# A change to a kernel

A Trainium2 kernel in raw Bass. Each change is traced through the code before it is run; then its result is given, and at the end why.

## The inputs

The reference program's inputs, by name, type and shape:

~~~text
x: float32 [12500, 32]
src: int32 [400000]
dst: int32 [400000]
edge_attr_16: float32 [400000, 16]
edge_attr_32: float32 [400000, 32]
L0_gnn_w1a: float32 [48, 96]
L0_gnn_b1a: float32 [96]
L0_gnn_w1b: float32 [96, 96]
L0_gnn_b1b: float32 [96]
L0_gnn_w2a: float32 [128, 48]
L0_gnn_b2a: float32 [48]
L0_gnn_w2b: float32 [48, 32]
L0_gnn_b2b: float32 [32]
L1_gnn_eps: float32 [1]
~~~

## The kernel

This version passes the check below. Parts that the changes do not touch are left out, as marked.

~~~python
from collections import namedtuple
from contextlib import ExitStack
import concourse.bass as bass
from concourse import mybir
P = 128
WINDOW = 48
WINDOW_SHARE_BITS = 16
WINDOW_SHARE = -(-(1 << WINDOW_SHARE_BITS) // WINDOW)
TILES = 5
CHUNK = TILES * P
SLOTS = 5
ROW_PAD = SLOTS
# ... lines 13 to 24 left out
Pick = namedtuple("Pick", "slot tile row place")
# ... lines 26 to 28 left out
LAYER_PICKS = ((tuple(pick for pick in PICK_TABLE if pick.tile == TILES - 1),) * 2,
               (PICK_TABLE, PICK_TABLE))
BATCH_SLOTS = ((0, 1), (2, 3), (4,))
BATCH_OF_SLOT = (0, 0, 1, 1, 2)
Turn = namedtuple("Turn", "half offset")
def number(turn):
    return 2 * turn.half + turn.offset
def odd(turn):
    return turn.offset % 2
def step_on(turn, steps):
    return Turn(turn.half, turn.offset + steps)
def before(turn, even_count, odd_count):
    passed = even_count * ((turn.offset + 1) // 2) + odd_count * (turn.offset // 2)
    return (even_count + odd_count) * turn.half + passed
# ... lines 43 to 46 left out
def since(homes, n):
    count = len(homes)
    for back in range(1, count + 1):
        if homes[(n - back) % count] == homes[n]:
            return back
def gnn_kernel(nc, x, src_cols, src_picks, dst_cols, dst_rows, edge16, edge32, w1a, b1a, w1b_t, b1b,
# ... lines 53 to 62 left out
    ITERS = CHUNKS // SLOTS
# ... lines 64 to 100 left out
    with ExitStack() as ctx:
# ... lines 102 to 143 left out
        def index(k, parity):
            return indices[:, parity, k, :]
        edges = sb("edges", [P, 2 * SLOTS, TILES * D])
        def slots_of(parity):
            return slice(parity * SLOTS, (parity + 1) * SLOTS)
        def edge_r(k, parity):
            return edges[:, parity * SLOTS + k, :].rearrange("p (t d) -> p t d", d=D)
        def edge_t(k, parity):
            return edges[:, parity * SLOTS + k, 0:P]
# ... lines 153 to 157 left out
        bank = [ctx.enter_context(nc.psum_tensor(f"bank{k}", [P, PSUM_COLS], F32)) for k in range(8)]
# ... lines 159 to 176 left out
        owners_in = [[sem("owners_in0")], [sem(f"owners_in1_{parity}") for parity in range(2)]]
# ... lines 178 to 194 left out
        def move_rows(engine, to, of, done):
            for rows in SPLIT_ROWS:
                engine.dma_start(to(rows), of(rows)).then_inc(done, 16)
        ROWS_MOVED = 16 * len(SPLIT_ROWS)
        def rows_of_batch(picks, b):
            rows = [pick.row for pick in picks if pick.slot in BATCH_SLOTS[b]]
            return slice(min(rows), max(rows) + 1)
        def load_owners(i, into, done):
            nc.sync.dma_start(into[:, :, :],
                              owner_rows[bass.ds(i, 1), :, :].rearrange("o r e -> (o r) e").partition_broadcast(P)
                              ).then_inc(done, 16)
# ... lines 206 to 291 left out
        def prepare(scope):
# ... lines 293 to 336 left out
            def copy_projected(copy, on, g, done):
# ... lines 338 to 340 left out
                copy(projected[0:NP, g % ROW_SLOTS, :, :],
                     bank[2 + g % 2][0:NP, 0:GROUP * H1].rearrange("p (j n) -> p j n", n=H1)).then_inc(done, 1)
            with nc.Block() as block:
                @block.sync
                def _(sp):
# ... lines 346 to 360 left out
                    for g in range(GROUPS):
                        done, count = moved(g)
                        sp.wait_ge(done, count)
# ... lines 364 to 454 left out
                def _(pe):
# ... lines 456 to 464 left out
                    for g in range(GROUPS):
# ... lines 466 to 470 left out
                        if g >= 2:
                            done, count = moved(g - 2)
                            pe.wait_ge(done, count)
# ... lines 474 to 481 left out
                        if g == TURN_CODES_AFTER - 1:
                            pe.wait_ge(codes_ready, 1)
                            for pick in sorted(PICK_TABLE, key=lambda pick: pick.row):
                                first = pick.row < FIRST_CODES
                                to = bank[6] if first else bank[7]
                                column = (pick.row if first else pick.row - FIRST_CODES) * P
                                turn_codes = nc.tensor.transpose(to[0:ITERS, column:column + P],
                                                                 codes[:, :, pick.place], ident[:, :])
                                if pick.row in (FIRST_CODES - 1, PICK_ROWS - 1):
                                    turn_codes.then_inc(codes_turned, 1)
                @block.vector
                def _(dve):
# ... lines 494 to 528 left out
                    def place():
# ... lines 530 to 544 left out
                    for step in range(LN_STEPS):
                        ahead = step + LEAD
                        for n, g in enumerate(groups_of(step)):
# ... lines 548 to 564 left out
                            if step == CODE_STEP + 1 and n == 2:
                                place()
# ... lines 567 to 572 left out
        def sum_near_windows(layer, scope):
            width, row, table = (SUMS, H1, projected_rows) if layer == 0 else (2 * D, D, hidden_rows)
            edge_in = sem(f"edge_in{layer}")
            gather_in = gathers_in[layer]
            multiplied = sem("multiplied") if layer == 0 else None
            added = sem(f"added{layer}")
            indexed = sem(f"indexed{layer}")
            laid_out = sem(f"laid_out{layer}")
            rectified = sem(f"rectified{layer}")
            hot = sem(f"hot{layer}")
            windows = sem(f"windows{layer}")
            summed = sem(f"summed{layer}")
            picks = LAYER_PICKS[layer]
            PICKS = [len(some) for some in picks]
            ROUND = sum(PICKS)
            NBATCHES = len(BATCH_SLOTS)
            squares_up = sem(f"squares_up{layer}")
            owners_hot = [sem(f"owners_hot{layer}_{b}") for b in range(NBATCHES)]
            pieces_summed = sem(f"pieces_summed{layer}")
            halves_summed = sem(f"halves_summed{layer}")
            pieces_placed = sem(f"pieces_placed{layer}")
            picked = sem(f"picked{layer}")
            picks_turned = sem("picks_turned") if layer == 0 else None
            picks_copied = sem("picks_copied") if layer == 0 else None
# ... lines 597 to 606 left out
            if layer:
# ... lines 608 to 610 left out
                rows_masked = sem("rows_masked")
                rows_split = sem("rows_split")
# ... lines 613 to 630 left out
            def owners_of(turn):
                return owner_homes[odd(turn) if layer else 0]
            def wait_for_owners(act, turn):
                if layer == 0:
                    act.wait_ge(owners_in[0][0], 16 * number(turn) + 16)
                else:
                    act.wait_ge(owners_in[1][odd(turn)], 16 * (turn.half + turn.offset // 2) + 16)
            placed_halves = placed_flat.rearrange("p (s f b) -> p s f b", s=2, f=D)
            placed_rows = [placed_halves[:, half, :, :] for half in range(2)]
            def batch_hot(b, parity):
                first = PIECES * P * sum(pick.slot < BATCH_SLOTS[b][0] for pick in picks[1])
                rows = rows_of_batch(picks[parity], b)
                return owner_hot[0:NP, first:first + PIECES * P * (rows.stop - rows.start)]
            def pick_hot(pick, j, parity):
                b = BATCH_OF_SLOT[pick.slot]
                hots = batch_hot(b, parity).rearrange("p (j s e) -> p j s e", j=PIECES, e=P)
                return hots[:, j, pick.row - rows_of_batch(picks[parity], b).start, :]
            if layer == 0:
                LOOK, SELECT = 3, 3
                edge_home = [k % 3 for k in range(SLOTS)]
                pick_home = [5 + n % 2 for n in range(ROUND)]
                wide_home = [0, 1, 2, 0, 1] * 2
            else:
                LOOK, SELECT = 2, 1
                pick_home = [0, 1, 2, 5, 6, 7, 0, 1, 2, 5, 6, 7, 2, 5]
            window_banks = (3, 4)
            summands = width if layer == 0 else SUMMANDS
            def summand(k, t):
                return message[k][:, t, 0:width] if layer == 0 else message_parts[:, k, t, :]
            def window_home(k, turn):
                return window_banks[(odd(turn) + k) % 2]
            placed_home = [n % 2 for n in range(ROUND)]
            ramp = {home: bank[home][:, PSUM_COLS - WINDOW:PSUM_COLS] for home in window_banks}
            GEN_STEP = (0, 1, 3) if layer == 0 else (0, 2, 4)
            piece_order = [PIECES - 1, *range(PIECES - 1)]
            products_of_a_pick = [(j, part) for j in piece_order for part in (part_high, part_low)]
            def picks_of(k, turn):
                return [n for n, pick in enumerate(picks[odd(turn)]) if pick.slot == k]
            def tiles_in(k, parity):
# ... lines 670 to 675 stand in the diff
                return slice(part * BLOCKS // OUT_PARTS, (part + 1) * BLOCKS // OUT_PARTS)
            def picks_ahead(k, turn):
                if layer == 0:
                    return sum(pick.slot < k - 1 for pick in picks[odd(turn)]) - (k == 0)
                return sum(pick.slot < k for pick in picks[odd(turn)])
            def at(turn, k):
                return step_on(turn, k // SLOTS), k % SLOTS
            FIRST, BEFORE_LAST, LAST = Turn(0, 0), Turn(0, ITERS - 2), Turn(0, ITERS - 1)
            HALVES = (ITERS - 1) // 2
            with nc.Block(no_gpsimd_drain=True) as block:
                @block.sync
                def _(sp):
                    def exchange_bounds():
                        sp.wait_ge(bounds_ready, 2)
                        sp.dma_start(base_line, low[0:ITERS, :]).then_inc(bounds_out, 16)
                        sp.dma_start(base_rows, low_i[0:ITERS, :]).then_inc(bounds_out, 16)
                        sp.dma_start(far_rows, far_n[0:ITERS, :]).then_inc(bounds_out, 16)
                        sp.wait_ge(bounds_out, 48)
                        sp.dma_start(base_all[:, :], base_line.rearrange("i s -> (i s)").partition_broadcast(P)
                                     ).then_inc(bounds_in, 16)
                        sp.dma_start(bases[:, :], base_rows.rearrange("i s -> (i s)").unsqueeze(0)
                                     ).then_inc(bounds_in, 16)
                        sp.dma_start(fars[:, :], far_rows.rearrange("i s -> (i s)").unsqueeze(0)
                                     ).then_inc(bounds_in, 16)
                    if layer == 0:
                        sp.dma_start(edges[0:EDGE_ROWS, slots_of(0), 0:P],
                                     edge16[0:SLOTS, :, :].rearrange("k d e -> d k e")).then_inc(edge_in, 16)
                    else:
                        sp.dma_start(edges[:, slots_of(0), :],
                                     edge32[0:SLOTS, :, :, :].rearrange("k p t d -> p k (t d)")).then_inc(edge_in, 16)
                    if layer == 0:
                        sp.wait_ge(owners_out, ROWS_MOVED)
                        load_owners(0, owner_in, owners_in[0][0])
                    else:
                        sp.wait_ge(hidden_read, 1)
                        load_owners(1, owners_of(Turn(0, 1)), owners_in[1][1])
                    if layer == 0:
                        sp.dma_start(destinations[:, :, :], dst_cols).then_inc(destinations_in, 16)
                        exchange_bounds()
                        sp.dma_start(eps_col[:, :], eps.partition_broadcast(P)).then_inc(late_weights_in, 16)
                        sp.dma_start(bias_self[:, :], b2a.partition_broadcast(P)).then_inc(late_weights_in, 16)
                        for j in range(2):
                            sp.dma_start(w_out[j * R_PAD:j * R_PAD + H2, j, :], w2b).then_inc(late_weights_in, 16)
                            sp.dma_start(w_out[j * R_PAD + H2:j * R_PAD + H2C, j, :],
                                         b2b.unsqueeze(0)).then_inc(late_weights_in, 16)
                    if layer == 0:
                        with sp.Fori(0, ITERS - 1) as i:
                            sp.wait_ge(squares_up, NBATCHES * i + NBATCHES)
                            load_owners(i + 1, owner_in, owners_in[0][0])
                    else:
                        def load_second_next(turn):
                            i = number(turn)
                            sp.wait_ge(squares_up, NBATCHES * i + NBATCHES)
                            load_owners(i + 2, owners_of(turn), owners_in[1][odd(turn)])
                        with sp.Fori(0, HALVES - 1) as half:
                            load_second_next(Turn(half, 0))
                            load_second_next(Turn(half, 1))
                        load_second_next(Turn(0, ITERS - 3))
                    if layer:
                        for part in range(OUT_PARTS):
                            sp.wait_ge(joined, (part + 1) * BATCHES // OUT_PARTS)
                            move_rows(sp, lambda rows: out_view[rows, out_blocks(part), :],
                                      lambda rows: nodes[rows, out_blocks(part), :], stored)
                        sp.wait_ge(stored, ROWS_MOVED * OUT_PARTS)
# ... lines 740 to 749 stand in the diff
                            if t == tiles_in(k, odd(turn)) // 2 and not first:
                                pool.wait_ge(halves_summed, picks_before(turn) + (picks_ahead(k, turn) + 1))
                                pool.sem_inc(opened, 1)
                            pool.indirect_dma_start(
                                gathered_rows(k, row)[:, t, :], None, table,
                                bass.IndirectOffsetOnAxis(ap=index(k, odd(turn))[:, t:t + 1], axis=0)
                            ).then_inc(gather_in[k], 16)
                    for k in range(SLOTS):
                        gathers(k, FIRST, first=True)
                    with pool.Fori(0, HALVES) as half:
                        for offset in (1, 2):
                            for k in range(SLOTS):
# ... lines 762 to 771 stand in the diff
                                bank[pick_home[home]][:, 0:PITCH * D].rearrange(
                                    "p (f b) -> p f b", b=PITCH)[:, :, 0:rows.shape[2]],
                                pick_hot(pick, j, odd(turn)), rows,
                                start=(m == 0), stop=(m == len(products_of_a_pick) - 1))
# ... lines 776 to 799 stand in the diff
                                                    start=(t == 0), stop=(t == TILES - 1))
                        last.then_inc(windows, 1)
                    def chunks(turn, first=False, last=False):
                        for k in range(SLOTS):
                            if not (last and k + LOOK >= SLOTS):
                                later, slot = at(turn, k + LOOK)
                                for n in picks_of(slot, later):
                                    sum_pieces(n, later)
                            if layer == 0 and not (last and k + 1 >= SLOTS):
                                later, slot = at(turn, k + 1)
                                edge_products(slot, later)
                            if layer == 0 and not (last and k + 2 >= SLOTS):
                                later, slot = at(turn, k + 2)
                                for n in picks_of(slot, later):
                                    turn_pick(n, later)
                            if not (first and k == 0):
                                earlier, slot = at(turn, k - 1)
                                scatter(slot, earlier)
                    pe.sem_inc(windows, SLOTS)
                    pe.wait_ge(ramps_ready, (layer + 1) * len(ramp))
                    pe.sem_inc(pieces_summed, ROUND)
                    if layer == 0:
                        pe.sem_inc(multiplied, SLOTS)
                        pe.sem_inc(picks_turned, ROUND)
                        pe.wait_ge(mean_weights_in, 16 * N_MEAN_WEIGHTS)
                        nc.tensor.matmul(bank[window_banks[1]][0:SUMS, 0:H2], w1b_ext_t[0:H1, :], w2a_low[0:H1, :],
# ... lines 826 to 836 stand in the diff
                    with pe.Fori(0, HALVES - 1) as half:
                        chunks(Turn(half, 1))
                        chunks(Turn(half, 2))
                    chunks(BEFORE_LAST)
                    chunks(LAST, last=True)
                    scatter(SLOTS - 1, LAST)
                    if layer:
                        pe.wait_ge(summed, SLOTS * ITERS + SLOTS)
                        for q in range(BATCHES):
                            if q >= len(bank):
                                pe.wait_ge(joined, q - len(bank) + 1)
                            for j in range(BATCH):
                                last = nc.tensor.transpose(bank[q % len(bank)][0:NP, j * P:(j + 1) * P],
                                                           sums[:, q * BATCH + j:N:BLOCKS], ident[:, :])
                            last.then_inc(turned, 1)
                @block.scalar
                def _(act):
# ... lines 854 to 861 stand in the diff
                        for j in range(PIECES):
                            last = nc.scalar.activation(hots[:, j, :], rows, ACT.Square,
                                                        bias=minus_piece[0:NP, j:j + 1], scale=1.0)
                        last.then_inc(squares_up, 1)
                        act.wait_ge(squares_up, NBATCHES * i + (b + 1))
# ... lines 867 to 888 stand in the diff
                                                 ACT.Relu).then_inc(rectified, 1)
                    def load_edges(turn):
                        i, slots = number(turn), slots_of(odd(turn))
                        if layer == 0:
                            act.dma_start(edges[0:EDGE_ROWS, slots, 0:P],
                                          edge16[bass.ds(SLOTS * i, SLOTS), :, :].rearrange("k d e -> d k e")
                                          ).then_inc(edge_in, 16)
                        else:
                            act.dma_start(edges[:, slots, :],
                                          edge32[bass.ds(SLOTS * i, SLOTS), :, :, :].rearrange("k p t d -> p k (t d)")
                                          ).then_inc(edge_in, 16)
                    def chunks(turn, last=False):
                        for k in range(SLOTS):
                            rectify(k, turn)
                            if k == 0 and not last:
                                load_edges(step_on(turn, 1))
                            if layer == 0 and not (last and k + 2 >= SLOTS):
                                later, slot = at(turn, k + 2)
                                for n in picks_of(slot, later):
                                    copy_pick(n, later)
                            if not last:
                                for b in range(NBATCHES):
                                    if GEN_STEP[b] == k:
                                        make_hots(b, step_on(turn, 1))
                    act.sem_inc(rectified, SLOTS)
                    if layer == 0:
                        act.sem_inc(picks_copied, ROUND)
                        make_hots(0, FIRST)
                        make_hots(1, FIRST)
                        act.wait_ge(bounds_ready, 2)
                        nc.scalar.copy(sums[:, SCRATCH_EDGES:SCRATCH_ROWS],
                                       zero_col[:, 0:1].broadcast_to([P, SCRATCH_ROWS - SCRATCH_EDGES])
                                       ).then_inc(cleared_low, 1)
                        for k in range(2):
                            for n in picks_of(k, FIRST):
                                copy_pick(n, FIRST)
                        make_hots(2, FIRST)
                    else:
                        make_hots(0, FIRST)
                        make_hots(1, FIRST)
                        make_hots(2, FIRST)
# ... lines 930 to 934 left out
                def _(dve):
                    def find_extremes():
                        dve.wait_ge(rows_in, ROWS_MOVED * SLOTS)
                        nc.vector.tensor_reduce(low[0:ITERS, :], by_iter[0:ITERS, :, :], AX.X, ALU.min
                                                ).then_inc(extremes, 1)
                        nc.vector.tensor_reduce(high[0:ITERS, :], by_iter[0:ITERS, :, :], AX.X, ALU.max
                                                ).then_inc(extremes, 1)
                        dve.wait_ge(extremes, 2)
                    def find_bounds():
                        nc.vector.memset(low_i[:, :], 0).then_inc(bound_steps, 1)
                        nc.vector.memset(far_n[:, :], 0).then_inc(bound_steps, 1)
                        dve.wait_ge(bound_steps, 2)
                        nc.vector.tensor_copy(low_i[0:ITERS, 0:SLOTS], low[0:ITERS, :]).then_inc(bounds_ready, 1)
                        nc.vector.tensor_tensor(far_i[0:ITERS, 0:SLOTS], high[0:ITERS, :], low[0:ITERS, :],
                                                ALU.subtract).then_inc(bound_steps, 1)
                        dve.wait_ge(bound_steps, 3)
                        nc.vector.tensor_scalar(far_i[0:ITERS, 0:SLOTS], far_i[0:ITERS, 0:SLOTS],
                                                float(WINDOW_SHARE), None, ALU.mult).then_inc(bound_steps, 1)
                        dve.wait_ge(bound_steps, 4)
                        nc.vector.tensor_single_scalar(far_n[0:ITERS, 0:SLOTS], far_i[0:ITERS, 0:SLOTS],
                                                       WINDOW_SHARE_BITS, ALU.arith_shift_right
                                                       ).then_inc(bounds_ready, 1)
                    def find_offsets():
                        dve.wait_ge(bounds_in, 48)
                        dve.wait_ge(destinations_in, 16)
                        nc.vector.tensor_tensor(offsets, destinations[:, :, :],
                                                spread(base_all[:, :], TILES, 2), ALU.subtract).then_inc(offset_ready, 1)
                        dve.wait_ge(offset_ready, 1)
                    def finish_preparation():
                        nc.vector.tensor_reduce(far_max[:, :], fars[:, :], AX.X, ALU.max).then_inc(farthest, 1)
                        dve.wait_ge(late_weights_in, 16 * N_LATE_WEIGHTS)
                        nc.vector.tensor_scalar(one_eps[:, :], eps_col[:, :], 1.0, None, ALU.add)
                        nc.vector.tensor_tensor(self_part[0:NP, :, :], self_part[0:NP, :, :],
# ... lines 968 to 980 stand in the diff
                            in1=bank[pick_home[place]][:, 0:PITCH * D].rearrange("p (f b) -> p f b", f=D),
# ... lines 982 to 1031 stand in the diff
                                                ALU.add).then_inc(summed, 1)
                    def lay_out(turn):
                        i, parity = number(turn), odd(turn)
                        nc.vector.tensor_copy(offsets_now[:, parity, :, :], offsets[:, bass.ds(SLOTS * i, SLOTS), :]
                                              ).then_inc(laid_out, 1)
                        nc.vector.tensor_copy(places_now[:, parity, :],
                                              places[:, bass.ds(i, 1), :].rearrange("p o r -> p (o r)")
                                              ).then_inc(laid_out, 1)
                    def next_indices(turn):
                        nc.vector.tensor_copy(indices[:, odd(turn), :, :],
                                              sources[:, bass.ds(SLOTS * number(turn), SLOTS), :]).then_inc(indexed, 1)
                    def chunks(turn, first=False, last=False):
                        if not last:
                            next_indices(step_on(turn, 1))
                            lay_out(step_on(turn, 1))
                        for k in range(SLOTS):
                            earlier, slot = at(turn, k - 2)
                            closes = not (first and k < 2)
                            base = window_base(slot, earlier) if closes else None
                            add_edges(k, turn)
                            if layer:
                                split_rows(k, turn)
                            if closes:
                                add_window(slot, earlier, base)
                            mark(k, turn)
                            if not (last and k + SELECT >= SLOTS):
                                later, slot = at(turn, k + SELECT)
                                for n in picks_of(slot, later):
                                    select(n, later)
                    for home in ramp:
                        nc.vector.tensor_copy(ramp[home], window_f[:, :]).then_inc(ramps_ready, 1)
                    dve.sem_inc(added, SLOTS)
                    dve.sem_inc(summed, SLOTS)
                    dve.sem_inc(pieces_placed, ROUND)
                    dve.sem_inc(picked, ROUND)
                    if layer == 0:
                        find_extremes()
                        find_bounds()
                    else:
                        nc.vector.scalar_tensor_tensor(out=nodes[0:NP, :, :], in0=hidden[0:NP, :, :],
                                                       scalar=one_eps[0:NP, 0:1], in1=nodes[0:NP, :, :],
                                                       op0=ALU.mult, op1=ALU.add).then_inc(hidden_read, 1)
                        nc.vector.memset(message_parts[:, :, :, 2 * D:SUMMANDS].bitcast(F32), 0.0)
                    if layer == 0:
                        dve.wait_ge(w_mean_made, 1)
                        nc.vector.tensor_copy(w_mean[0:SUMS, 0:H2], bank[window_banks[1]][0:SUMS, 0:H2]
                                              ).then_inc(w_mean_copied, 1)
                        find_offsets()
# ... lines 1080 to 1086 stand in the diff
                    if layer == 0:
                        finish_preparation()
                    with dve.Fori(0, HALVES - 1) as half:
                        chunks(Turn(half, 1))
                        chunks(Turn(half, 2))
                    chunks(BEFORE_LAST)
                    chunks(LAST, last=True)
                    for k in (SLOTS - 2, SLOTS - 1):
                        add_window(k, LAST, window_base(k, LAST))
                    dve.wait_ge(summed, SLOTS * ITERS + SLOTS)
                    def join(q, half, done):
                        b = slice(q * BATCH, (q + 1) * BATCH)
                        turned_rows = bank[q % len(bank)][0:NP, 0:BATCH * P].rearrange("p (b n) -> p b n", n=P)
                        nc.vector.tensor_tensor(nodes[0:NP, b, :], nodes[0:NP, b, :],
                                                turned_rows[:, :, half * D:(half + 1) * D], ALU.add).then_inc(done, 1)
                    if layer:
                        for q in range(BATCHES + 1):
                            if q < BATCHES:
                                dve.wait_ge(turned, q + 1)
                                join(q, 0, joined_high)
                            if q:
                                dve.wait_ge(joined_high, q)
                                join(q - 1, 1, joined)
        def sum_far_windows(layer):
            width, row, table = (SUMS, H1, projected_rows) if layer == 0 else (D, D, hidden_rows)
            staged, edge_in, multiplied = far_staged, far_edge_in, far_multiplied
            gather_in = gathers_in[0]
            near = [TILES - sum(pick.slot == k for pick in LAYER_PICKS[0][0]) for k in range(SLOTS)]
            gathers_done = [16 * ITERS * (near[k] + TILES * layer) for k in range(SLOTS)]
            far_onehot = messages[:, TILES:2 * TILES, 0:WINDOW]
            added, moved, hot, window = far_added, far_moved, far_hot, far_window
            def clear(*used):
                for s in used:
                    nc.sync.sem_clear(s)
                nc.all_engine_barrier()
            def chunk_messages(i, k):
                chunk = SLOTS * i + k
                with nc.Block() as block:
                    @block.sync
                    def _(sp):
                        sp.dma_start(index(0, 0), src_cols[:, bass.ds(chunk, 1), :].rearrange("p o t -> p (o t)")
                                     ).then_inc(staged, 16)
                        if layer == 0:
                            sp.dma_start(edge_t(0, 0)[0:EDGE_ROWS, :], edge16[bass.ds(chunk, 1), :, :].rearrange(
                                "o d e -> (o d) e")).then_inc(edge_in, 16)
                        else:
                            sp.dma_start(edge_r(0, 0), edge32[bass.ds(chunk, 1), :, :, :].rearrange(
                                "o p t d -> (o p) t d")).then_inc(edge_in, 16)
# ... lines 1135 to 1143 left out
                    def _(pe):
                        if layer == 0:
                            pe.wait_ge(edge_in, 16)
                            nc.tensor.matmul(bank[0][:, 0:TILES * H1], edge_t(0, 0)[0:EDGE_ROWS + 1, :],
                                             w_edge[0:EDGE_ROWS + 1, :, :].rearrange("p t n -> p (t n)"),
                                             start=True, stop=True).then_inc(multiplied, 1)
                    @block.scalar
                    def _(act):
                        act.wait_ge(added, 1)
                        nc.scalar.activation(message[0][:, :, 0:row], gathered_rows(0, row), ACT.Relu)
                    @block.vector
                    def _(dve):
# ... lines 1156 to 1158 left out
                        if layer == 0:
                            dve.wait_ge(multiplied, 1)
                            other = bank[0][:, 0:TILES * H1].rearrange("p (t n) -> p t n", n=H1)
                        else:
                            dve.wait_ge(edge_in, 16)
                            other = edge_r(0, 0)
                        nc.vector.tensor_tensor(gathered_rows(0, row), gathered_rows(0, row), other,
                                                ALU.add).then_inc(added, 1)
                clear(staged, edge_in, multiplied, added)
            def add_window(base, w):
                with nc.Block() as block:
                    @block.vector
                    def _(dve):
# ... lines 1172 to 1174 left out
                        nc.vector.tensor_tensor(far_onehot, spread(window_f[:, :], TILES, 1),
                                                spread(far_offset[:, :], WINDOW, 2), ALU.is_equal).then_inc(hot, 1)
# ... lines 1177 to 1182 left out
                    def _(pe):
                        pe.wait_ge(hot, 1)
# ... lines 1185 to 1188 left out
                clear(moved, hot, window)
# ... lines 1190 to 1208 left out
            update = sb("update", [P, AHEAD, BATCH, R_PAD], scope=scope)
# ... lines 1210 to 1425 left out
~~~

## The check

Each version is built for the chip and then run in the instruction-level simulator with its race detector on. The run must end, and the outputs must be finite and agree with the reference within bounds. A version can fail by a data race, a semaphore race, a deadlock, NaN or inf, wrong values, a read of memory that it has not written, or a refusal by the build. The simulator fills memory that was never written with NaN and refuses most reads of bytes that still belong to an earlier tile. The race detector takes semaphore waits and drains, with what follows from them, as order. Queue order serves between TensorE's matmuls and transposes, except in the row-tile case below; on another engine it does not order a compute instruction's write after an earlier compute instruction's read, whatever the distance. It also counts as data races, when nothing orders them, two engines on one PSUM bank and 32-partition quadrant, reads included; two matmuls from different row tiles of one tiling mode into one bank and quadrant; and two Pool instructions in which different Q7 cores both read or both write the same 16 partitions, the cores being counted from each operand's start partition. A wait on an engine's compute instruction covers its earlier compute instructions. Most reads of SBUF or PSUM bytes last written under another tensor's name are refused, padding included.

## Change 1, to the kernel above

~~~diff
--- before.py
+++ after.py
@@ -670,6 +670,8 @@
                 return TILES - sum(pick.slot == k for pick in picks[parity])
             def picks_before(turn):
                 return before(turn, *PICKS)
+            def chunks_before(turn):
+                return before(turn, SLOTS, SLOTS)
             def place_in_round(n, turn):
                 return n + (PICKS[0] if odd(turn) else 0)
             def out_blocks(part):
@@ -740,10 +742,10 @@
                 @block.gpsimd
                 def _(pool):
                     def gathers(k, turn, first=False):
-                        i = number(turn)
-                        pool.wait_ge(rectified, SLOTS * i + (k + 1))
+                        pool.wait_ge(rectified, chunks_before(turn) + (k + 1))
                         if not first:
-                            pool.wait_ge(indexed, i)
+                            if k == 0:
+                                pool.wait_ge(indexed, number(turn))
                             pool.wait_ge(pieces_summed, picks_before(turn) + (ROUND + picks_ahead(k, turn)))
                         pool.sem_inc(opened, 1)
                         for t in range(tiles_in(k, odd(turn))):
@@ -762,10 +764,12 @@
                                 gathers(k, Turn(half, offset))
                 @block.tensor
                 def _(pe):
-                    def sum_pieces(n, turn):
+                    def sum_pieces(n, turn, early=False):
                         pick, home = picks[odd(turn)][n], place_in_round(n, turn)
-                        pe.wait_ge(owners_hot[BATCH_OF_SLOT[pick.slot]], number(turn) + 1)
-                        pe.wait_ge(pieces_placed, picks_before(turn) + (n + ROUND + 1 - since(pick_home, home)))
+                        if n == picks_of(BATCH_SLOTS[BATCH_OF_SLOT[pick.slot]][0], turn)[0]:
+                            pe.wait_ge(owners_hot[BATCH_OF_SLOT[pick.slot]], number(turn) + 1)
+                        if early or layer and since(pick_home, home) < 6:
+                            pe.wait_ge(pieces_placed, picks_before(turn) + (n + ROUND + 1 - since(pick_home, home)))
                         for m, (j, part) in enumerate(products_of_a_pick):
                             rows = piece_of(part, j)
                             last = nc.tensor.matmul(
@@ -776,24 +780,23 @@
                             if m == len(products_of_a_pick) // 2 - 1:
                                 last.then_inc(halves_summed, 1)
                         last.then_inc(pieces_summed, 1)
-                    def turn_pick(n, turn):
+                    def turn_pick(n, turn, early=False):
                         pe.wait_ge(picked, picks_before(turn) + (n + ROUND + 1))
-                        pe.wait_ge(picks_copied, picks_before(turn) + (n + ROUND))
+                        if early:
+                            pe.wait_ge(picks_copied, picks_before(turn) + (n + ROUND))
                         nc.tensor.transpose(bank[7][:, 0:P], wide_rows[wide_home[place_in_round(n, turn)]][:, :],
                                             ident[:, :]).then_inc(picks_turned, 1)
                     def edge_products(k, turn):
-                        i = number(turn)
-                        pe.wait_ge(edge_in, 16 * i + 16)
+                        if k == 0:
+                            pe.wait_ge(edge_in, 16 * number(turn) + 16)
                         pe.wait_ge(picks_copied, picks_before(turn) + (picks_of(k, turn)[0] + ROUND + 1))
-                        pe.wait_ge(rectified, SLOTS * i + (k + SLOTS + 1 - since(edge_home, k)))
                         nc.tensor.matmul(bank[edge_home[k]][:, 0:TILES * H1], edge_t(k, odd(turn)),
                                          w_edge[:, :, :].rearrange("p t n -> p (t n)"),
                                          start=True, stop=True).then_inc(multiplied, 1)
                     def scatter(k, turn):
-                        i = number(turn)
-                        pe.wait_ge(rectified, SLOTS * i + (k + SLOTS + 1))
-                        pe.wait_ge(hot, SLOTS * i + (k + 1))
-                        pe.wait_ge(summed, SLOTS * i + (k + SLOTS + 1 - len(window_banks)))
+                        pe.wait_ge(rectified, chunks_before(turn) + (k + SLOTS + 1))
+                        pe.wait_ge(hot, chunks_before(turn) + (k + 1))
+                        pe.wait_ge(summed, chunks_before(turn) + (k + SLOTS + 1 - len(window_banks)))
                         for t in range(TILES):
                             last = nc.tensor.matmul(bank[window_home(k, turn)][0:summands, 0:WINDOW],
                                                     summand(k, t), onehot[k][:, t, :],
@@ -826,11 +829,11 @@
                                          start=True, stop=True).then_inc(w_mean_made, 1)
                     for k in range(LOOK):
                         for n in picks_of(k, FIRST):
-                            sum_pieces(n, FIRST)
+                            sum_pieces(n, FIRST, early=layer == 0 and n >= 2)
                     if layer == 0:
                         for k in range(2):
                             for n in picks_of(k, FIRST):
-                                turn_pick(n, FIRST)
+                                turn_pick(n, FIRST, early=True)
                         edge_products(0, FIRST)
                         pe.wait_ge(w_mean_copied, 1)
                     chunks(FIRST, first=True)
@@ -854,8 +857,10 @@
                     def make_hots(b, turn):
                         i, past = number(turn), step_on(turn, -1)
                         used = [n for k in BATCH_SLOTS[b] for n in picks_of(k, past)]
-                        wait_for_owners(act, turn)
-                        act.wait_ge(pieces_summed, picks_before(past) + (ROUND + used[-1] + 1))
+                        if b == 0:
+                            wait_for_owners(act, turn)
+                        if layer and b < 2:
+                            act.wait_ge(pieces_summed, picks_before(past) + (ROUND + used[-1] + 1))
                         whole_batch = batch_hot(b, odd(turn))
                         hots = whole_batch.rearrange("p (j e) -> p j e", j=PIECES)
                         rows = owners_of(turn)[0:NP, rows_of_batch(picks[odd(turn)], b), :].rearrange("p r e -> p (r e)")
@@ -867,22 +872,18 @@
                         nc.scalar.activation(whole_batch, whole_batch.bitcast(F32), ACT.Relu, bias=1.0,
                                              scale=-1.0).then_inc(owners_hot[b], 1)
                     def copy_pick(n, turn):
+                        slot = picks[odd(turn)][n].slot
                         act.wait_ge(picks_turned, picks_before(turn) + (n + ROUND + 1))
-                        slot = picks[odd(turn)][n].slot
-                        act.wait_ge(multiplied, SLOTS * number(turn) + (slot + 1))
                         nc.scalar.copy(edge_t(slot, odd(turn))[PICK_ROW:P, :], bank[7][PICK_ROW:P, 0:P]
                                        ).then_inc(picks_copied, 1)
                     def rectify(k, turn):
-                        i = number(turn)
-                        act.wait_ge(windows, SLOTS * i + (k + 1))
                         if layer:
-                            act.wait_ge(rows_split, SLOTS * i + (k + 1))
+                            act.wait_ge(rows_split, chunks_before(turn) + (k + 1))
                             nc.scalar.activation(message_parts[:, k, :, 0:2 * D], message[k][:, :, 0:2 * D],
                                                  ACT.Relu).then_inc(rectified, 1)
                         else:
-                            act.wait_ge(added, SLOTS * i + (k + SLOTS + 1))
+                            act.wait_ge(added, chunks_before(turn) + (k + SLOTS + 1))
                             tiles = tiles_in(k, odd(turn))
-                            act.wait_ge(multiplied, SLOTS * i + (k + SLOTS + 1))
                             nc.scalar.activation(message[k][:, TILES - 1, 0:row],
                                                  bank[edge_home[k]][:, (TILES - 1) * H1:TILES * H1], ACT.Relu)
                             nc.scalar.activation(message[k][:, 0:tiles, 0:row], gathered_rows(k, row)[:, 0:tiles, :],
@@ -968,13 +969,15 @@
                                                 spread(bias_self[0:NP, :], BLOCKS, 1), ALU.add)
                         dve.wait_ge(farthest, 1)
                         nc.vector.tensor_copy(far_flag[:, :], far_max[:, :])
-                    def select(n, turn):
+                    def select(n, turn, early=False):
                         pick, place = picks[odd(turn)][n], place_in_round(n, turn)
                         placed = placed_rows[placed_home[place]]
                         done = picks_before(turn)
                         dve.wait_ge(pieces_summed, done + (n + ROUND + 1))
-                        dve.wait_ge(picked, done + (n + ROUND + 1 - since(placed_home, place)))
-                        dve.wait_ge(laid_out, 2 * number(turn) + 2)
+                        if layer or early:
+                            dve.wait_ge(picked, done + (n + ROUND + 1 - since(placed_home, place)))
+                        if n == 0:
+                            dve.wait_ge(laid_out, 2 * number(turn) + 2)
                         nc.vector.scalar_tensor_tensor(
                             out=placed[:, :, :], in0=spread(window_f[:, 0:PITCH], D, 1),
                             scalar=places_now[:, odd(turn), pick.place:pick.place + 1],
@@ -982,50 +985,44 @@
                             op0=ALU.is_equal, op1=ALU.mult).then_inc(pieces_placed, 1)
                         dve.wait_ge(pieces_placed, done + (n + ROUND + 1))
                         if layer == 0:
-                            dve.wait_ge(picks_turned, done + (n + ROUND + 1 - since(wide_home, place)))
                             rows = wide_rows[wide_home[place]][:, PICK_ROW:P]
                         else:
-                            dve.wait_ge(rectified, SLOTS * number(turn) + (pick.slot + 1))
                             rows = gathered_rows(pick.slot, row)[:, pick.tile, :]
                         nc.vector.tensor_reduce(rows, placed[:, :, :], AX.X, ALU.add).then_inc(picked, 1)
                     def mark(k, turn):
-                        i = number(turn)
-                        dve.wait_ge(windows, SLOTS * i + (k + 1))
-                        dve.wait_ge(laid_out, 2 * i + 2)
                         nc.vector.tensor_tensor(
                             onehot[k][:, :, :], spread(ramp[window_home(k, turn)], TILES, 1),
                             spread(offsets_now[:, odd(turn), k, :], WINDOW, 2), ALU.is_equal).then_inc(hot, 1)
                     def add_edges(k, turn):
-                        i, counts = number(turn), [16 * tiles_in(k, parity) for parity in range(2)]
+                        counts = [16 * tiles_in(k, parity) for parity in range(2)]
                         dve.wait_ge(gather_in[k], before(turn, *counts) + counts[odd(turn)])
                         if layer == 0:
-                            dve.wait_ge(multiplied, SLOTS * i + (k + SLOTS + 1))
+                            dve.wait_ge(multiplied, chunks_before(turn) + (k + SLOTS + 1))
                             tiles = tiles_in(k, odd(turn))
                             other = bank[edge_home[k]][:, 0:tiles * H1].rearrange("p (t n) -> p t n", n=H1)
                         else:
-                            dve.wait_ge(edge_in, 16 * i + 16)
+                            if k == 0:
+                                dve.wait_ge(edge_in, 16 * number(turn) + 16)
                             dve.wait_ge(picked, picks_before(turn) + (picks_of(k, turn)[-1] + ROUND + 1))
                             tiles = TILES
                             other = edge_r(k, odd(turn))
                         rows = gathered_rows(k, row)[:, 0:tiles, :]
                         nc.vector.tensor_tensor(rows, rows, other, ALU.add).then_inc(added, 1)
                     def split_rows(k, turn):
-                        i = number(turn)
                         rows = gathered_rows(k, row)
                         high, low_rest = message[k][:, :, 0:D], message[k][:, :, D:2 * D]
-                        dve.wait_ge(added, SLOTS * i + (k + SLOTS + 1))
+                        dve.wait_ge(added, chunks_before(turn) + (k + SLOTS + 1))
                         nc.vector.tensor_scalar(high.bitcast(I32), rows.bitcast(I32), HIGH_BITS, HIGH_BITS,
                                                 ALU.arith_shift_right, ALU.logical_shift_left
                                                 ).then_inc(rows_masked, 1)
-                        dve.wait_ge(rows_masked, SLOTS * i + (k + 1))
+                        dve.wait_ge(rows_masked, chunks_before(turn) + (k + 1))
                         nc.vector.tensor_tensor(low_rest, rows, high, ALU.subtract).then_inc(rows_split, 1)
                     def window_base(k, turn):
                         return dve.value_load(bases[0:1, bass.ds(ROW_PAD * number(turn) + k, 1)], min_val=0,
                                               max_val=N - 1)
                     def add_window(k, turn, base):
-                        i = number(turn)
-                        dve.wait_ge(windows, SLOTS * i + (k + SLOTS + 1))
-                        dve.wait_ge(summed, SLOTS * i + (k + SLOTS))
+                        dve.wait_ge(windows, chunks_before(turn) + (k + SLOTS + 1))
+                        dve.wait_ge(summed, chunks_before(turn) + (k + SLOTS))
                         nc.vector.tensor_tensor(sums[0:width, bass.ds(base, WINDOW)],
                                                 sums[0:width, bass.ds(base, WINDOW)],
                                                 bank[window_home(k, turn)][0:width, 0:WINDOW],
@@ -1080,7 +1077,7 @@
                     lay_out(FIRST)
                     for k in range(SELECT):
                         for n in picks_of(k, FIRST):
-                            select(n, FIRST)
+                            select(n, FIRST, early=n >= 2)
                     if layer == 0:
                         dve.wait_ge(cleared_low, 1)
                     chunks(FIRST, first=True)
~~~

### Trace

1. Hunks in order.
- `chunks_before(turn)` is new, used in semaphore targets.
- `gathers`: `indexed` is waited only at k=0.
- `sum_pieces`: `owners_hot` only at a batch's first pick; `pieces_placed` only if early, or in layer 1 with since < 6 (pick banks).
- `turn_pick`: `picks_copied` only if early (bank 7).
- `edge_products`: `edge_in` only at k=0; `rectified` dropped (banks 0-2).
- `scatter`: targets rewritten. The prelude passes `early`.
- `make_hots`: owners wait only for b=0; `pieces_summed` only in layer 1, b<2 (`owner_hot`).
- `copy_pick`: `multiplied` dropped. `rectify`: `windows` and `multiplied` dropped.
- `select`: `picked` dropped in layer 0 unless early, `laid_out` only at n=0, `picks_turned` and `rectified` dropped.
- `mark`: `windows` and `laid_out` dropped. `add_edges`: layer 1 `edge_in` only at k=0.

2. Targets. `before(turn, 5, 5)` = 10·half + 5·((offset+1)//2) + 5·(offset//2). Offsets 0, 1, 2 give 0, 5, 10 plus 10·half, equal to SLOTS·number. With ITERS−1 the sum is again 5·offset. Below, c = 5i+k. Wide and pick home tables give ROUND 10 in layer 0 (one pick per slot) and 14 in layer 1 (seven per turn).

3. Waits kept once per turn. `indexed`, `edge_in`, `laid_out` and the owners target do not depend on k, n or b, and the k=0, n=0 or b=0 call comes first on its queue. Batch b's first pick is the first pick of slots 0, 2, 4, so `owners_hot` is met before the others. `edge_products(0, FIRST)` waits 16 itself. These close.

4. Layer 0 `sum_pieces`: can bank 5 or 6 be overwritten while `select` reads it? PE chunk c issues sum c+3, product c+1, turn c+2, scatter c−1. Sum c+3 needs placed c+1. PE chunk c−1 ran `turn_pick` c+1, which waits `picked` c+1, and that reduce follows its `pieces_placed` wait. First trip: sum 2 is early and waits 10+1; sum 3 follows turn 1. Turn 1: sum 5 at c=2 follows turn 4−... corrected: it follows turn 3 in chunk 1, and placed 3 is what it needs. Covered.

5. Layer 1 `sum_pieces`. since over [0,1,2,5,6,7,0,1,2,5,6,7,2,5] is 8,8,4,4,8,8,6,6,6,6,6,6,4,4. The waits at distance 4 stay. For distance 6, sums of slot c+2 run in PE chunk c, after scatter c−2, which waits `hot` c−2; `mark` c−2 follows `select` of slot c−2. Not yet ordered are slots c−1..c+1 plus those inside c+2. Seven picks lie over five slots with at least one each (`picks_of(k, turn)[0]` and `[-1]` are taken for every slot), so four consecutive slots hold at most 6, and pick n−6 lies in slot c−2 or earlier. First turn: n=6 is in slot 4, summed in chunk 2 after scatter 0. Distance 8 is easier. The threshold of 6 is exact.

6. `turn_pick` into bank 7 needs copy n−1 finished. In chunk c, `edge_products` c+1 first waits `picks_copied` of pick c+1; the turn is c+2. The prelude turns are early. On the last turn both stop together at the end. Ordered.

7. `edge_products`: homes [0,1,2,0,1], so slots 0 and 1 reuse a bank after only two chunks. Product c+1 then needs `rectify` c−1, while scatter c−2 gives only c−2. Is there another path? Product c+1 waits `picks_copied` c+1; ACT issues that copy in chunk c−1, after `rectify` c−1. A wait on an engine's compute instruction covers its earlier compute instructions, and `rectify` waited `added`, so the DVE read of the bank is done too. For product 3 (bank 0), copy 3 follows rectify 1 and so rectify 0. Covered.

8. `make_hots` layer 0, overwriting `owner_hot` read by PE. b=0 at k=0 follows `copy_pick` of slot 2, which waits turn 2; that follows sum 3. b=1 at k=1 follows turn 3, after sum 4. b=2 at k=3 follows the turn of the next slot 0. Layer 1 b=2 at k=4 follows `rectify(4)`, through `rows_split`, then `picked` of slot 4, then DVE's `pieces_summed` wait. All safe.

9. `copy_pick` overwrites rows last multiplied ten chunks back; `rectify` c before it waits `added` c, behind `multiplied` c. `load_edges` after `rectify(0)` has the same path, so the previous turn's products are done.

10. `rectify` writes `message[k]` (layer 0) or `message_parts` (layer 1), read by scatter c−5. It waits `added` or `rows_split` of c; DVE chunk c−1 earlier waited `windows` for c−3. The first turn has no reader. The bank value is present because DVE's add waited `multiplied` of the same chunk. In layer 1 `split_rows` overwrites `message[k]`, read by ACT at c−5; scatter c−3 waited `rectified` c−3. Closed.

11. `select`, layer 0: `placed` n%2 was read by reduce n−2 on the same engine. The Trainium skill says same-engine order does not replace a semaphore for reads after writes, and the checker says so for writes after reads. `select` n−1 waits its own `pieces_placed`, an instruction after reduce n−2, which covers it. `wide_rows` reuse distances are 2,2,5,3,3; select c+3 needs turn c+1, and it waits `pieces_summed` c+3, a sum PE issues one chunk after that turn. Layer 1 reduce rewrites gathered rows read by `split_rows` a turn earlier; many `pieces_placed` waits lie between.

12. `mark` c: does onehot or the ramp bank race with scatter? In the same DVE chunk `add_window` c−2 waits `windows` c−2, covering onehot use c−5 and the same-parity bank; scatter c−1 uses the other bank. In FIRST k=0,1 no scatter is earlier; `w_mean_made` or `pieces_summed` orders the ramp copy through PE's `ramps_ready` wait. `offsets_now` is covered: select n=0 of this turn was issued in the previous turn (or prelude) and waited 2i+2. The next `lay_out` overwrites offsets read by `mark(4)`; the select after it in chunk 4 waits `pieces_placed`, which covers that read.

13. Semaphores and progress. No wait target rises and none is new, so no cycle is added. Each next `edge_in` or owners load still follows a consumer's wait on the previous one, through `added`, `rows_split` or `squares_up`.

14. The riskiest access is `edge_products` writing a bank two chunks after its last use; `edge_products`' own `picks_copied` wait closes it, since the copy is issued after that `rectify`. The layer 1 pick banks at distance 6 come next and fit exactly. No fault is found; the forecast is a pass.

Verdict before the run: it passes the check (chance of passing: 91 in 100).

### Result

The version passed the check.

## Why change 1 passed

A near version failed with a data race:

~~~text
PsumBankConflict: PSUM bank conflict (core 0): DVE READ(bank5) and the earlier PE WRITE(bank5) both use PSUM bank 5, partitions 0-31, and nothing orders them: the earlier instruction is PE instruction #125 and engine DVE is only synchronized with PE instructions through #97.
Prior Instruction I-1182 :  PE Matmult out=[dt.float32@bank5_set:[[512, 128], [16, 32], [1, 14]]] in=[dt.float32r@part_low_set+2240:[[3200, 125], [1, 448]], dt.float32r@owner_hot0_set+3072:[[4480, 125], [1, 128]]] start_tensor_calc=False stop_tensor_calc=True tile_size=(128, 128) tile_position=(0, 0)  update:S[pieces_summed0]++1
[cut]
~~~

From that version to this one (the hunks that bear on the fault; 3 others are left out):

~~~diff
--- before.py
+++ after.py
@@ -765,9 +765,9 @@
                 @block.tensor
                 def _(pe):
-                    def sum_pieces(n, turn):
+                    def sum_pieces(n, turn, early=False):
                         pick, home = picks[odd(turn)][n], place_in_round(n, turn)
                         if n == picks_of(BATCH_SLOTS[BATCH_OF_SLOT[pick.slot]][0], turn)[0]:
                             pe.wait_ge(owners_hot[BATCH_OF_SLOT[pick.slot]], number(turn) + 1)
-                        if layer and since(pick_home, home) < 6:
+                        if early or layer and since(pick_home, home) < 6:
                             pe.wait_ge(pieces_placed, picks_before(turn) + (n + ROUND + 1 - since(pick_home, home)))
                         for m, (j, part) in enumerate(products_of_a_pick):
@@ -828,9 +830,9 @@
                     for k in range(LOOK):
                         for n in picks_of(k, FIRST):
-                            sum_pieces(n, FIRST)
+                            sum_pieces(n, FIRST, early=layer == 0 and n >= 2)
                     if layer == 0:
                         for k in range(2):
                             for n in picks_of(k, FIRST):
-                                turn_pick(n, FIRST)
+                                turn_pick(n, FIRST, early=True)
                         edge_products(0, FIRST)
                         pe.wait_ge(w_mean_copied, 1)
~~~

The weakest place is the start of layer 0. `pick_home = [5 + n % 2 for n in range(ROUND)]` puts picks 0 and 2 in bank 5, and the prelude sums all `LOOK` = 3 slots before its first `turn_pick`. In steady state, sum c+3 needs `select` c+1 to have read the bank. `turn_pick` c+1, one PE chunk earlier, gives that through its wait on `picked`. In the prelude nothing stands before sum 2 except `early=layer == 0 and n >= 2`, which waits `pieces_placed` for 0 + (2 + 10 + 1 - 2) = 11, the increment of `select(0)`.

The near version lacks that argument and wait. Its message names the last product of a layer 0 sum. `owner_hot0_set+3072` is 7·128·2 + 5·256, that is pick 2, piece 5, the last in `piece_order`. PE #125 and #97 are 28 matmuls apart, two picks of 14 products. So the DVE read is `select(0)`, ordered only after sum 0, while sum 2 writes its bank.

The rule comes from the message and the check: two engines on one PSUM bank and quadrant need an order. The Trainium skill's PSUM page reports the same collision on trn2. Here a loss of data could also follow, since sum 2 may overwrite the sum that `select(0)` still needs.

The trace in hindsight. The forecast was right, and step 4 decided it: it shows `turn_pick` carrying the order in the loop and says that sum 2 "is early and waits 10+1". The near run confirms that this wait is needed.

Step 12 is false in one detail: "In FIRST k=0,1 no scatter is earlier". At k=1 `scatter(0)` can already run; it uses bank 3 while `mark(1)` reads bank 4, so no conflict follows.

Step 6 is also false in one detail: "On the last turn both stop together at the end". With `last`, `turn_pick` is left out from k=3 and `edge_products` only at k=4. Every turn that is issued still has a product before it in its chunk, so the order holds.

Step 14 ranks `edge_products` as riskiest, yet the near run broke at the prelude sum. Step 5 takes its picks as sorted by slot, and `PICK_TABLE` is left out. The pass settles steps 5, 7 and 11 in the simulator only.

To carry over. When a bank-reuse wait is dropped because a later-stage wait in the loop implies it, replay the prelude, where several stages of one kind are issued before the first instruction that carries the implied order.
